# A change to a kernel

A Trainium2 kernel in raw Bass. Each change is traced through the code before it is run; then its result is given, and at the end why.

## The inputs

From the reference program:

~~~python
kernel_name = 'mk_early_fusion_d2_tok_img1024_r4_b6b0b3'
~~~

The reference program's inputs, by name, type and shape:

~~~text
x: float32 [32, 3, 96, 96]
txt: float32 [32, 32, 256]
L0_tok_ln1_g: float32 [768]
L0_tok_ln1_b: float32 [768]
L0_tok_W_proj: float32 [768, 256]
L0_tok_b_proj: float32 [256]
L0_tok_ln2_g: float32 [256]
L0_tok_ln2_b: float32 [256]
L0_tok_cls_token: float32 [1, 1, 256]
L0_tok_pos_emb: float32 [1, 37, 256]
L0_attn_w_qkv: float32 [256, 768]
L0_attn_w_proj: float32 [256, 256]
L0_attn_b_proj: float32 [256]
L0_ffn_Wr: float32 [256, 8]
L0_ffn_W1: float32 [8, 256, 1024]
L0_ffn_W2: float32 [8, 1024, 256]
L1_attn_weight: float32 [4096, 256]
L1_ffn_clip_x: float32 [1]
L1_ffn_clip_down: float32 [1]
L1_ffn_w_gate: float32 [704, 256]
L1_ffn_w_up: float32 [704, 256]
L1_ffn_w_down: float32 [256, 704]
~~~

## The kernel

This version passes the check below. Parts that the changes do not touch are left out, as marked.

~~~python
from contextlib import ExitStack
import concourse.bass as bass
from concourse import mybir
F32 = mybir.dt.float32
F32R = mybir.dt.float32r
BF16 = mybir.dt.bfloat16
I32 = mybir.dt.int32
U32 = mybir.dt.uint32
ALU = mybir.AluOpType
ACT = mybir.ActivationFunctionType
X = mybir.AxisListType.X
EPS = 1e-5
NB = 32
NPT = 36
NT = 69
D = 256
NH = 16
HD = D // NH
HP = 32
PAIRS = NB // 2
SIDE = 6
PIX = 16
ROWS = 3 * PIX
NE = 8
CAP = NB * NT // NE
# ... lines 26 to 36 left out
        def _(sp):
            for s in used:
                sp.sem_clear(s)
def tokens(nc, k, ins):
    with ExitStack() as ctx:
        sb = lambda n, s, d=F32: ctx.enter_context(nc.sbuf_tensor(n, s, d))
        used = []
        sem = lambda n: used.append(ctx.enter_context(nc.semaphore(n))) or used[-1]
        img = [sb("img_hi", [128, ROWS, 96]), sb("img_lo", [64, ROWS, 96])]
        size = [128, 64]
        xn = [sb("xn_hi", [128, SIDE, ROWS * PIX]), sb("xn_lo", [64, SIDE, ROWS * PIX])]
# ... lines 48 to 56 left out
        st = [sb(f"tok_st{g}", [size[g], SIDE, 2, 6]) for g in range(2)]
        mv = [sb(f"tok_mv{g}", [size[g], SIDE, 2]) for g in range(2)]
        rs = [sb(f"tok_rs{g}", [size[g], SIDE]) for g in range(2)]
        xt = [sb(f"tok_xt{i}", [128, 6, 384]) for i in range(2)]
        zt = sb("tok_zt", [128, 2, NB, NPT])
        st2 = sb("tok_st2", [NPT, NB, 6])
        mv2 = sb("tok_mv2", [NPT, NB, 2])
# ... lines 64 to 66 left out
        s_w = sem("s_tok_w")
# ... lines 68 to 72 left out
        s_st = sem("s_tok_stats")
        s_mv = sem("s_tok_meanvar")
        s_ve = sem("s_tok_vareps")
        s_rs = sem("s_tok_rstd")
# ... lines 77 to 79 left out
        s_z = sem("s_tok_z")
        s_ze = sem("s_tok_z_evacuated")
        s_zt = sem("s_tok_z_tokens")
        s_st2 = sem("s_tok_stats2")
        s_mv2 = sem("s_tok_meanvar2")
        s_ve2 = sem("s_tok_vareps2")
        s_rs2 = sem("s_tok_rstd2")
        s_zn = sem("s_tok_zn")
        zero = sb("zero", [92, 6 * D])
        s_zero = sem("s_zero")
        bk = k.bank
        block = ctx.enter_context(nc.Block())
# ... lines 92 to 242 left out
    sb = lambda n, s, d=F32: ctx.enter_context(nc.sbuf_tensor(n, s, d))
# ... lines 244 to 272 left out
        sb = lambda n, s, d=F32: ctx.enter_context(nc.sbuf_tensor(n, s, d))
        used = []
        sem = lambda n: used.append(ctx.enter_context(nc.semaphore(n))) or used[-1]
        two = lambda n, s, d=F32: [sb(f"{n}{i}", s, d) for i in range(2)]
        four = lambda n, s, d=F32: [sb(f"{n}{i}", s, d) for i in range(4)]
        H = k.H
        st = two("at_st", [NT, 2, 6])
        mv = two("at_mv", [NT, 2, 2])
        rs = two("at_rs", [NT, 2])
# ... lines 282 to 293 left out
        s_st, s_mv, s_ve, s_rs, s_hn = (sem(f"s_at_{n}") for n in ("stats", "meanvar", "vareps", "rstd", "hn"))
# ... lines 295 to 297 left out
        s_S, s_mx, s_sub, s_exp, s_sum, s_rc, s_nrm = (
            sem(f"s_at_{n}") for n in ("scores", "max", "sub", "exp", "sum", "recip", "norm"))
        s_T, s_te, s_PV, s_xa, s_xd, s_hb = (
            sem(f"s_at_{n}") for n in ("turned", "turned_sb", "pv", "out_by_act", "out_by_dve", "bias"))
# ... lines 302 to 305 left out
        LAST = PAIRS - 1
        HT, Q, K, V, PROJ, BACK = range(6)
# ... lines 308 to 343 left out
        block = ctx.enter_context(nc.Block())
# ... lines 345 to 383 left out
            def turn(i, q, u):
                n = unit(i, q, u)
                pe.wait_ge(s_nrm, n + 1)
                if not (isinstance(n, int) and n == 0):
                    pe.wait_ge(s_te, n)
                for h in range(8):
                    x = pe.transpose(tb[0:NT, h // 4, NT * (h % 4):NT * (h % 4) + NT],
                                     eb[u][:, NT * h:NT * h + NT], k.ident[0:NT, 0:NT])
                x.then_inc(s_T, 1)
# ... lines 393 to 467 left out
            def turned(i, q, u):
                act.wait_ge(s_T, unit(i, q, u) + 1)
                copy(ets[u % 2][:].rearrange("p (c t) -> p c t", c=2), tb[0:NT, :, 0:CW]).then_inc(s_te, 1)
# ... lines 471 to 620 left out
def route(nc, k, ins):
    G = 4
    with ExitStack() as ctx:
        sb = lambda n, s, d=F32: ctx.enter_context(nc.sbuf_tensor(n, s, d))
        used = []
        sem = lambda n: used.append(ctx.enter_context(nc.semaphore(n))) or used[-1]
        two = lambda n, s, d=F32: [sb(f"{n}{i}", s, d) for i in range(2)]
# ... lines 628 to 632 left out
        st = two("rt_st", [NT, G, 6])
        mv = two("rt_mv", [NT, G, 2])
        rs = two("rt_rs", [NT, G])
        xm = two("rt_x", [NT, G, D])
        xT = two("rt_xT", [128, 2, G * NT])
# ... lines 638 to 640 left out
        ix = sb("rt_expert", [NT, G])
# ... lines 642 to 648 left out
        sl = two("rt_slot", [NT, G], U32)
        se = sb("rt_sum", [NT, G])
        s_w, s_c, s_st, s_ve, s_rs, s_x = (sem(f"s_rt_{n}") for n in ("w", "const", "stats", "vareps", "rstd", "x"))
        s_T, s_xT, s_lg, s_ch, s_dl, s_e = (
            sem(f"s_rt_{n}") for n in ("turned", "xT", "logits", "step", "less", "exp"))
        s_oh, s_rk, s_sl = (sem(f"s_rt_{n}") for n in ("onehot", "rank", "slot"))
        s_sc = [sem(f"s_rt_scattered{i}") for i in range(2)]
# ... lines 656 to 665 stand in the diff
                sp.wait_ge(s_sc[q], 16 * G * GN // 2)
        @block.tensor
        def _(pe):
            def group(i, q):
                n = i * 2 + q
                pe.wait_ge(s_x, n + 1)
                if not (isinstance(i, int) and i == 0 and q == 0):
                    pe.wait_ge(s_xT, n)
# ... lines 674 to 679 left out
                for j in range(G):
                    for c in range(2):
                        x = pe.matmul(bk[2 + q][0:NT, NE * j:NE * j + NE], xT[q][:, c, NT * j:NT * j + NT],
# ... lines 683 to 685 left out
                o = bk[4 + q][0:NT, 0:G * NE]
                pe.matmul(o, tri[:], oh[q][:].rearrange("p g e -> p (g e)"), start=True, stop=False)
                pe.matmul(o, ones[:], seen[q][:].rearrange("p g e -> p (g e)"), start=False,
                          stop=True).then_inc(s_rk, 1)
# ... lines 690 to 698 stand in the diff
                n = i * 2 + q
                act.wait_ge(s_T, n + 1)
                act.activation(xT[q][:], k.ps[:, 0:2, 0:G * NT], ACT.Copy).then_inc(s_xT, 1)
                act.wait_ge(s_dl, n + 1)
# ... lines 703 to 711 stand in the diff
                pool.wait_ge(s_ve, i * 2 + (q + 1))
                pool.tensor_tensor(rs[q][:], rs[q][:], k.mhalf[0:NT, 0:G], ALU.pow).then_inc(s_rs, 1)
            def scatter(i, q):
                pool.wait_ge(s_sl, i * 2 + (q + 1))
                pool.sem_inc(k.s_hold, 1)
                for j in range(G):
# ... lines 718 to 723 stand in the diff
            pool.wait_ge(s_c, 2)
# ... lines 725 to 743 left out
        def _(dve):
# ... lines 745 to 765 left out
                def step(x):
                    n[0] += 1
                    x.then_inc(s_ch, 1)
                    dve.wait_ge(s_ch, i * (2 * STEPS) + (q * STEPS + n[0]))
# ... lines 770 to 824 left out
            ln_stats(0, 1)
# ... lines 826 to 831 stand in the diff
    clear(nc, used)
def expert_weights(sp, k, ins, e, q):
    pick = lambda n: ins[n][bass.ds(e, 1), :, :].rearrange("a r c -> (a r) c")
    sp.dma_start(k.w1[q][:], pick("L0_ffn_W1").rearrange("(c p) f -> p c f", p=128)).then_inc(k.s_w1[q], 16)
    sp.dma_start(k.w2[q][:], pick("L0_ffn_W2").rearrange("(f p) d -> p f d", p=128)).then_inc(k.s_w2[q], 16)
def experts(nc, k, ins):
    R, J = 92, 3
    NF = FF // 128
    with ExitStack() as ctx:
        sb = lambda n, s, d=F32: ctx.enter_context(nc.sbuf_tensor(n, s, d))
        sem = lambda n: ctx.enter_context(nc.semaphore(n))
        two = lambda n, s, d=F32: [sb(f"{n}{i}", s, d) for i in range(2)]
        xe = two("ex_x", [R, J, D])
        xT = two("ex_xT", [128, 2, CAP])
# ... lines 846 to 852 left out
        s_T, s_xT, s_h, s_y, s_yT, s_B, s_ye = (
            sem(f"s_ex_{n}") for n in ("turned", "xT", "hidden", "y", "yT", "back", "y_sb"))
        s_hs = [sem("s_ex_h_by_act"), sem("s_ex_h_by_dve")]
        s_out = [sem(f"s_ex_out{i}") for i in range(2)]
        bk = k.bank
        LAST = NE // 2 - 1
# ... lines 859 to 861 left out
        block = ctx.enter_context(nc.Block())
        @block.gpsimd
        def _(pool):
            tied_weights(nc, k, ins, pool, wst, s_win, s_whi, s_wlo)
        @block.sync
        def _(sp):
            def load(i, q):
                if not (isinstance(i, int) and i == 0):
                    sp.wait_ge(s_T, i * 2 + (q - 1))
                sp.dma_start(xe[q][:], pick(xd, i * 2 + q)).then_inc(s_xe[q], 16)
            def weights(i, q):
# ... lines 873 to 890 left out
            def turn(i, q):
                n = i * 2 + q
                pe.wait_ge(s_xe[q], i * 16 + 16)
                if not (isinstance(i, int) and i == 0 and q == 0):
                    pe.wait_ge(s_xT, n)
                for c in range(2):
                    for j in range(J):
                        x = pe.transpose(bk[c][:, R * j:R * j + R], xe[q][:, j, 128 * c:128 * c + 128],
                                         k.ident[0:R, 0:R])
                x.then_inc(s_T, 1)
# ... lines 901 to 947 left out
        def _(act):
            def expert(i, q):
                n = i * 2 + q
                for f in range(0, NF, 2):
                    act.wait_ge(s_h, n * NF + f + 1)
                    act.activation(hid[q][:, f, :], bk[2][:, 0:CAP], ACT.Relu).then_inc(s_hs[0], 1)
                act.wait_ge(s_y, n + 1)
                act.activation(yT[q][:], k.ps[:, 4:6, 0:CAP], ACT.Copy).then_inc(s_yT, 1)
            with act.Fori(0, NE // 2) as i:
                expert(i, 0)
                expert(i, 1)
# ... lines 959 to 983 left out
def tied_weights(nc, k, ins, pool, wst, s_in, s_hi, s_lo):
    w = ins["L1_attn_weight"].rearrange("(h c p) e -> p h c e", c=2, p=128)
    def load(g):
        pool.dma_start(wst[g % 2][:], w[:, 4 * g:4 * g + 4]).then_inc(s_in[g % 2], 16)
    load(0)
    load(1)
    for g in range(4):
        flat = lambda t: t.rearrange("p h c e -> p (h c e)")
        hi, lo, src = flat(k.wlh[:, 4 * g:4 * g + 4]), flat(k.wll[:, 4 * g:4 * g + 4]), flat(wst[g % 2][:])
# ... lines 993 to 1000 left out
def tied_attention(nc, k, ins):
    with ExitStack() as ctx:
        sb = lambda n, s, d=F32: ctx.enter_context(nc.sbuf_tensor(n, s, d))
        used = []
        sem = lambda n: used.append(ctx.enter_context(nc.semaphore(n))) or used[-1]
        two = lambda n, s, d=F32: [sb(f"{n}{i}", s, d) for i in range(2)]
# ... lines 1007 to 1009 left out
        st = sb("ta_st", [NT, 2, 6])
        mv = sb("ta_mv", [NT, 2, 2])
        rs = sb("ta_rs", [NT, 2])
        xn = two("ta_x", [NT, 2, D])
# ... lines 1014 to 1025 left out
        s_z, s_sl, s_row, s_st, s_mv, s_ve, s_rs, s_xn = (
            sem(f"s_ta_{n}") for n in ("zeroed", "slot", "row_added", "stats", "mv", "vareps", "rstd", "x"))
        s_yg = [sem(f"s_ta_rows{p}") for p in range(2)]
        s_xh, s_xl, s_F, s_yT = (sem(f"s_ta_{n}") for n in ("xhi", "xlo", "front", "yT"))
        s_yd, s_S, s_exp, s_sum, s_rc, s_nrm, s_T, s_ah, s_al = (
            sem(f"s_ta_{n}") for n in ("ydiag", "scores", "exp", "sum", "recip", "norm", "turned", "at_hi", "at_lo"))
        s_av, s_oh, s_ol = (sem(f"s_ta_{n}") for n in ("av", "o_hi", "o_lo"))
        s_W0 = sem("s_ta_first_half_by_w")
# ... lines 1034 to 1039 stand in the diff
        wb = [k.bank[6], k.bank[7]]
        QUADS = NB // 4
        LAST = QUADS - 1
        zero = lambda n: isinstance(n, int) and n == 0
        def later(Q, u, d):
            if u + d < 8:
                return Q, u + d
            if isinstance(Q, int) and Q == LAST:
# ... lines 1048 to 1056 left out
        block = ctx.enter_context(nc.Block())
# ... lines 1058 to 1086 left out
            def turn(Q, u):
                n = unit(Q, u)
                pe.wait_ge(s_nrm, n + 1)
                if not zero(n):
                    pe.wait_ge(s_al, n)
                for h in range(8):
                    x = pe.transpose(tb[0:NT, h // 4, NT * (h % 4):NT * (h % 4) + NT],
                                     eb[u % 4][:, NT * h:NT * h + NT], k.ident[0:NT, 0:NT])
                x.then_inc(s_T, 1)
# ... lines 1096 to 1185 left out
            def turned(Q, u):
                act.wait_ge(s_T, unit(Q, u) + 1)
                copy(ah[u % 2][:].rearrange("p (c t) -> p c t", c=2), tb[0:NT, :, 0:CW]).then_inc(s_ah, 1)
# ... lines 1189 to 1223 left out
        def _(dve):
# ... lines 1225 to 1260 left out
            def turned(Q, u):
                dve.wait_ge(s_ah, unit(Q, u) + 1)
                r = lambda t: t.rearrange("p (c t) -> p c t", c=2)
                dve.tensor_tensor(r(al[u % 2][:]), tb[0:NT, :, 0:CW], r(ah[u % 2][:]),
                                  ALU.subtract).then_inc(s_al, 1)
            def values(Q, u, c):
# ... lines 1267 to 1269 left out
                dve.tensor_tensor(r(ol), vb[:, :, 0:CW].rearrange("p j (h t) -> p j h t", h=4), r(oh),
                                  ALU.subtract).then_inc(s_ol, 1)
            def add(Q, p):
# ... lines 1273 to 1278 stand in the diff
                    n1 = later(Q, u, 1)
                    if not first and u in (2, 3):
                        add(Q - 1, u - 2)
# ... lines 1282 to 1285 left out
                        ln_apply(Q + 1, (u - 3) // 2)
                    if nxt and u in (1, 3):
# ... lines 1288 to 1302 stand in the diff
                if not zero(Q):
                    pool.wait_ge(s_row, Q * 2 + (p - 1))
                    pool.sem_inc(k.s_hold, 1)
                pool.tensor_copy(sl[p][:], k.slot[:, bass.ds(Q * 4 + 2 * p, 2)]).then_inc(s_sl, 1)
                pool.wait_ge(s_sl, Q * 2 + (p + 1))
                pool.sem_inc(k.s_hold, 1)
                for j in range(2):
                    pool.indirect_dma_start(out=yg[p][j][:], out_offset=None, in_=k.yd[:],
                                            in_offset=bass.IndirectOffsetOnAxis(sl[p][:, j:j + 1], 0),
                                            bounds_check=NE * CAP - 1, oob_is_err=False).then_inc(s_yg[p], 16)
# ... lines 1313 to 1318 stand in the diff
                pool.tensor_tensor(xl[:, v, :], xn[p][:], xh[:, v, :], ALU.subtract).then_inc(s_xl, 1)
            def diagonal(Q, u):
# ... lines 1321 to 1334 left out
            def quad(Q, first, nxt):
                for u in range(8):
# ... lines 1337 to 1343 left out
                    if not first and u == 0:
                        x_low(Q, 1)
                    if nxt and u in (0, 1):
# ... lines 1347 to 1352 stand in the diff
            pool.wait_ge(s_z, 4)
            rows(0, 0)
            rows(0, 1)
            rstd(0, 0)
            rstd(0, 1)
            for u in range(3):
                diagonal(0, u)
            x_low(0, 0)
# ... lines 1361 to 1372 stand in the diff
    GT = G * NT
# ... lines 1374 to 1396 stand in the diff
        ih = sb("ml_ih", [128, 1])
# ... lines 1398 to 1533 stand in the diff
            xq = [c2.enter_context(nc.sbuf_tensor(f"ml_xq{i}", [NT, G, D], F32)) for i in range(2)]
            xb = [c2.enter_context(nc.sbuf_tensor(f"ml_xb{i}", [NT, G, D], BF16)) for i in range(2)]
# ... lines 1536 to 1543 stand in the diff
                def _(pool):
# ... lines 1545 to 1550 stand in the diff
                def _(pe):
                    def group(i, q):
                        n = i * 2 + q
                        pe.wait_ge(s_xb, n + 1)
                        if not (isinstance(i, int) and i == 0 and q == 0):
                            pe.wait_ge(s_xT, n)
# ... lines 1557 to 1583 left out
                def _(act):
                    def whole(i, q):
                        n = i * 2 + q
                        act.wait_ge(s_q2, n + 1)
                        if not (isinstance(i, int) and i == 0):
                            act.wait_ge(s_T, n - 1)
                        act.activation(xb[q][:], xq[q][:], ACT.Identity, bias=magic[0:NT, 0:1]).then_inc(s_xb, 1)
                    def group(i, q, nxt):
# ... lines 1592 to 1598 left out
                        for m in range(MI):
# ... lines 1600 to 1604 left out
                            act.activation(gt[m % 2][0:p, :], bk[2 + m % 2][0:p, 0:GT], ACT.Silu,
                                           scale=sg[0:p, m:m + 1]).then_inc(s_gt, 1)
                            if m == 2 and nxt:
                                whole(*((i, 1) if q == 0 else (i + 1, 0)))
                    act.wait_ge(s_z, 3)
# ... lines 1610 to 1612 left out
                    with act.Fori(1, GN // 2 - 1) as i:
                        group(i, 0, True)
                        group(i, 1, True)
                    group(GN // 2 - 1, 0, True)
                    group(GN // 2 - 1, 1, False)
# ... lines 1618 to 1631 stand in the diff
                            scaled(*((i, 1) if q == 0 else (i + 1, 0)))
                        for m in range(MI):
                            r = n * MI + m
                            p = PART[m]
                            dve.wait_ge(s_up, r + 1)
                            dve.wait_ge(s_gt, r + 1)
                            h = hh[0:p, m, bass.ds(i * (2 * GT) + q * GT, GT)]
                            dve.scalar_tensor_tensor(h, bk[4 + m % 2][0:p, 0:GT], su[0:p, m:m + 1],
                                                     gt[m % 2][0:p, :], ALU.mult, ALU.mult).then_inc(s_h, 1)
                            dve.wait_ge(s_h, r + 1)
                            dve.tensor_reduce(hmx[0:p, bass.ds(r, 1)], h, X, ALU.max,
                                              apply_absolute_value=True).then_inc(s_mx, 1)
# ... lines 1644 to 1659 left out
        with ExitStack() as c2:
# ... lines 1661 to 1663 left out
            magic = c2.enter_context(nc.sbuf_tensor("ml_magic2", [128, 1], F32))
            s_z, s_q1, s_q2, s_hb, s_D, s_dn, s_res = (
                sem(f"s_md_{n}") for n in ("zero", "q1", "q2", "hb", "down", "scaled", "residual"))
# ... lines 1667 to 1669 left out
                def _(sp):
                    with sp.Fori(0, GN) as g:
                        sp.wait_ge(s_res, g + 1)
                        for a, b, c in ((0, NPT, 1), (NPT, NPT + 1, 0), (NPT + 1, NT, NPT + 1)):
                            sp.dma_start(out[bass.ds(g * G, G), c:c + b - a, :].rearrange("b s d -> s b d"),
                                         k.H[a:b, bass.ds(g * G, G), :]).then_inc(s_out, 16)
                    sp.wait_ge(s_out, 48 * GN)
                @block.gpsimd
                def _(pool):
                    pool.memset(magic[:], -ROUND).then_inc(s_z, 1)
                    with pool.Fori(0, GN // 2) as i:
                        for q in range(2):
                            pool.wait_ge(s_dn, i * (2 * G) + (q * G + G))
                            h = k.samples(i * (2 * G) + q * G, G)
                            pool.tensor_tensor(h, h, dn[q][:].rearrange("p j d -> p (j d)"), ALU.add).then_inc(s_res, 1)
# ... lines 1685 to 1695 left out
                    def group(i, q, nxt):
                        if nxt:
                            scaled(*((i, 1) if q == 0 else (i + 1, 0)))
                        if not (isinstance(i, int) and i == 0):
                            dve.wait_ge(s_res, i * 2 + (q - 1))
                        for j in range(G):
                            dve.wait_ge(s_D, i * (2 * G) + (q * G + j + 1))
                            dve.tensor_tensor(dn[q][:, j, :], bk[j % 4][0:NT, 0:D], srow[:], ALU.mult).then_inc(s_dn, 1)
# ... lines 1704 to 1712 left out
                def _(act):
                    act.wait_ge(s_z, 1)
                    def whole(i, q):
                        n = i * 2 + q
                        act.wait_ge(s_q2, n + 1)
                        if not (isinstance(i, int) and i == 0):
                            act.wait_ge(s_D, i * (2 * G) + (q * G - G))
                        act.activation(hb[q][:, :, :, 0:NT].rearrange("p m j t -> p (m j) t"),
                                       hq[q][:].rearrange("p m (j t) -> p (m j) t", j=G), ACT.Identity,
                                       bias=magic[:, 0:1]).then_inc(s_hb, 1)
                    whole(0, 0)
                    whole(0, 1)
                    with act.Fori(1, GN // 2) as i:
                        whole(i, 0)
                        whole(i, 1)
                @block.tensor
                def _(pe):
                    def group(i, q):
                        pe.wait_ge(s_hb, i * 2 + (q + 1))
                        for j in range(G):
                            if not (isinstance(i, int) and i == 0 and q == 0):
                                pe.wait_ge(s_dn, i * (2 * G) + (q * G + j - G + 1))
                            for m in range(MI):
                                p = PART[m]
                                x = pe.matmul(bk[j % 4][0:NT, 0:D], hb[q][0:p, m, j, 0:NT], wdT[0:p, m, :],
                                              start=(m == 0), stop=(m == MI - 1))
                            x.then_inc(s_D, 1)
                    group(0, 0)
                    group(0, 1)
                    with pe.Fori(1, GN // 2) as i:
                        group(i, 0)
                        group(i, 1)
def build(nc, ins, out, stages):
    with ExitStack() as ctx:
        sb = lambda n, s, d=F32: ctx.enter_context(nc.sbuf_tensor(n, s, d))
        sem = lambda n: ctx.enter_context(nc.semaphore(n))
        k = Shared()
        k.ps = ctx.enter_context(nc.psum_tensor("ps", [128, 8, 512], F32))
        k.bank = [k.ps[:, b, :] for b in range(8)]
        k.H = sb("H", [NT, NB, D])
        k.sample = lambda b: k.H[:, bass.ds(b, 1), :].rearrange("p a d -> p (a d)")
        k.samples = lambda b, n: k.H[:, bass.ds(b, n), :].rearrange("p a d -> p (a d)")
        k.ident = sb("ident", [128, 128])
        k.mhalf = sb("minus_half", [128, 8])
        k.mask = sb("head_mask", [128, 8])
        k.sem = sem
        k.s_go = sem("s_constants")
        k.s_hold = sem("s_waits_held")
        constants(nc, k, sem)
        k.slot = sb("slot", [NT, NB], U32)
        k.gate = sb("gate", [NT, NB])
# ... lines 1764 to 1769 stand in the diff
        if stages > 1:
            attention(nc, k, ins)
        attn.close()
        if stages > 2:
            with ExitStack() as tied:
                k.wlh = tied.enter_context(nc.sbuf_tensor("tied_w_hi", [128, NH, 2, D], F32R))
                k.wll = tied.enter_context(nc.sbuf_tensor("tied_w_lo", [128, NH, 2, D], F32R))
# ... lines 1777 to 1810 left out
        def _(sp):
            for a, b, c in ((0, NPT, 1), (NPT, NPT + 1, 0), (NPT + 1, NT, NPT + 1)):
                sp.dma_start(out[:, c:c + b - a, :].rearrange("b s d -> s b d"), k.H[a:b, :, :]).then_inc(s_out, 16)
            sp.wait_ge(k.s_xd0, k.xd0)
            sp.wait_ge(s_out, 48)
# ... lines 1816 to 1835 left out
~~~

## The check

Each version is built for the chip and then run in the instruction-level simulator with its race detector on. The run must end, and the outputs must be finite and agree with the reference within bounds. A version can fail by a data race, a semaphore race, a deadlock, NaN or inf, wrong values, a read of memory that it has not written, or a refusal by the build. The simulator fills memory that was never written with NaN and refuses most reads of bytes that still belong to an earlier tile. The race detector takes semaphore waits and drains, with what follows from them, as order. Queue order serves between TensorE's matmuls and transposes, except in the row-tile case below; on another engine it does not order a compute instruction's write after an earlier compute instruction's read, whatever the distance. It also counts as data races, when nothing orders them, two engines on one PSUM bank and 32-partition quadrant, reads included; two matmuls from different row tiles of one tiling mode into one bank and quadrant; and two Pool instructions in which different Q7 cores both read or both write the same 16 partitions, the cores being counted from each operand's start partition. A wait on an engine's compute instruction covers its earlier compute instructions. Most reads of SBUF or PSUM bytes last written under another tensor's name are refused, padding included.

## Change 1, to the kernel above

~~~diff
--- before.py
+++ after.py
@@ -656,10 +656,12 @@
         bk = k.bank
         GN = NB // G
         STEPS = 18
+        weights = MlpWeights(nc, k, ins, ctx, sem)
         block = ctx.enter_context(nc.Block())
         @block.sync
         def _(sp):
             sp.dma_start(wr[:], ins["L0_ffn_Wr"].rearrange("(c p) e -> p c e", p=128)).then_inc(s_w, 16)
+            weights.load(sp)
             for e in range(2):
                 expert_weights(sp, k, ins, e, e)
             for q in range(2):
@@ -690,9 +692,12 @@
             pe.wait_ge(s_w, 16)
             group(0, 0)
             group(0, 1)
-            with pe.Fori(1, GN // 2) as i:
+            with pe.Fori(1, GN // 2 - 1) as i:
                 group(i, 0)
                 group(i, 1)
+            weights.turn(pe)
+            group(GN // 2 - 1, 0)
+            group(GN // 2 - 1, 1)
         @block.scalar
         def _(act):
             def group(i, q):
@@ -703,9 +708,14 @@
                 act.activation(dl[q][:], dl[q][:], ACT.Exp).then_inc(s_e, 1)
             group(0, 0)
             group(0, 1)
-            with act.Fori(1, GN // 2) as i:
+            weights.whole(act)
+            with act.Fori(1, GN // 2 - 1) as i:
                 group(i, 0)
                 group(i, 1)
+            weights.turned(act)
+            group(GN // 2 - 1, 0)
+            group(GN // 2 - 1, 1)
+            weights.sigmoid(act)
         @block.gpsimd
         def _(pool):
             def rstd(i, q):
@@ -718,6 +728,7 @@
                     pool.indirect_dma_start(out=k.xd[:], out_offset=bass.IndirectOffsetOnAxis(sl[q][:, j:j + 1], 0),
                                             in_=xm[q][:, j, :], in_offset=None, bounds_check=NE * CAP - 1,
                                             oob_is_err=False).then_inc(s_sc[q], 16)
+            weights.pads(pool)
             pool.memset(ones[:], 1.0)
             pool.memset(tri[:], 1.0).then_inc(s_c, 1)
             pool.iota(lane_i[:], pattern=[[0, G], [1, NE]], base=0, channel_multiplier=0).then_inc(s_c, 1)
@@ -826,6 +837,7 @@
             ln_apply(0, 0)
             dve.wait_ge(s_c, 5)
             groups(0, True)
+            weights.scales(dve)
             with dve.Fori(1, GN // 2 - 1) as i:
                 groups(i, True)
             groups(GN // 2 - 1, False)
@@ -1034,6 +1046,11 @@
         s_Wg = sem("s_ta_group_by_w")
         s_wT = [sem(f"s_ta_wT{e}") for e in range(2)]
         s_B, s_add = sem("s_ta_back"), sem("s_ta_added")
+        st2 = sb("ta_st2", [NT, 2, 6])
+        mv2 = sb("ta_mv2", [NT, 2, 2])
+        y2 = sb("ta_y2", [NT, 2, D])
+        s_st2, s_mv2, s_ve2, s_rs2, s_y2, s_mx, s_z2 = (
+            sem(f"s_ta_next_{n}") for n in ("stats", "mv", "vareps", "rstd", "y", "max", "zeroed"))
         sc = k.ps[:, 0:2, :]
         tb = k.ps[:, 2:4, :]
         vb = k.ps[:, 4:6, :]
@@ -1273,6 +1290,33 @@
                 dve.wait_ge(s_B, Q * 2 + (p + 1))
                 h = k.samples(Q * 4 + 2 * p, 2)
                 dve.tensor_tensor(h, h, vb[0:NT, 0, :], ALU.add).then_inc(s_add, 1)
+            def next_stats(Q, p):
+                m = Q * 2 + (p + 1)
+                dve.wait_ge(s_add, m)
+                dve.sem_inc(k.s_hold, 1)
+                for j in range(2):
+                    x = dve.bn_stats(st2[:, j, :], k.sample(Q * 4 + (2 * p + j)))
+                x.then_inc(s_st2, 1)
+                dve.wait_ge(s_st2, m)
+                dve.sem_inc(k.s_hold, 1)
+                for j in range(2):
+                    x = dve.bn_aggr(mv2[:, j, :], st2[:, j, :])
+                x.then_inc(s_mv2, 1)
+                dve.wait_ge(s_mv2, m)
+                dve.tensor_scalar(k.rs[:, bass.ds(Q * 4 + 2 * p, 2)], mv2[:, :, 1], EPS, None, ALU.add)
+                dve.tensor_copy(k.mv[:, bass.ds(Q * 4 + 2 * p, 2), :].rearrange("p a s -> p (a s)"),
+                                mv2[:].rearrange("p a s -> p (a s)")).then_inc(s_ve2, 1)
+            def next_max(Q, p):
+                m = Q * 2 + (p + 1)
+                dve.wait_ge(s_rs2, m)
+                for j in range(2):
+                    b = Q * 4 + (2 * p + j)
+                    x = dve.tensor_scalar(y2[:, j, :], k.sample(b), k.mv[:, bass.ds(b, 1), 0],
+                                          k.rs[:, bass.ds(b, 1)], ALU.subtract, ALU.mult)
+                x.then_inc(s_y2, 1)
+                dve.wait_ge(s_y2, m)
+                dve.tensor_reduce(k.amx[0:NT, bass.ds(Q * 4 + 2 * p, 2)], y2[:], X, ALU.max,
+                                  apply_absolute_value=True).then_inc(s_mx, 1)
             def quad(Q, first, nxt):
                 for u in range(8):
                     turned(Q, u)
@@ -1288,15 +1332,24 @@
                         add_rows(Q + 1, (u - 1) // 2)
                     if nxt and u in (2, 4):
                         ln_stats(Q + 1, (u - 2) // 2)
+                    if not first and u in (4, 6):
+                        next_stats(Q - 1, (u - 4) // 2)
+                    if not first and u in (5, 7):
+                        next_max(Q - 1, (u - 5) // 2)
                     values(Q, u, 1)
+            dve.memset(k.amx[:], 0.0).then_inc(s_z2, 1)
+            dve.wait_ge(s_z2, 1)
             for p in range(2):
                 add_rows(0, p)
                 ln_stats(0, p)
                 ln_apply(0, p)
             sums(0, 0)
             all_quads(dve, quad)
-            add(LAST, 0)
-            add(LAST, 1)
+            for p in range(2):
+                add(LAST, p)
+                next_stats(LAST, p)
+            for p in range(2):
+                next_max(LAST, p)
         @block.gpsimd
         def _(pool):
             def rows(Q, p):
@@ -1313,6 +1366,10 @@
             def rstd(Q, p):
                 pool.wait_ge(s_ve, Q * 2 + (p + 1))
                 pool.tensor_tensor(rs[:], rs[:], k.mhalf[0:NT, 0:2], ALU.pow).then_inc(s_rs, 1)
+            def next_rstd(Q, p):
+                pool.wait_ge(s_ve2, Q * 2 + (p + 1))
+                v = k.rs[:, bass.ds(Q * 4 + 2 * p, 2)]
+                pool.tensor_tensor(v, v, k.mhalf[0:NT, 0:2], ALU.pow).then_inc(s_rs2, 1)
             def x_low(Q, p):
                 pool.wait_ge(s_xh, Q * 2 + (p + 1))
                 v = slice(2 * p, 2 * p + 2)
@@ -1347,6 +1404,8 @@
                         rows(Q + 1, u)
                     if nxt and u in (2, 4):
                         rstd(Q + 1, (u - 2) // 2)
+                    if not first and u in (4, 6):
+                        next_rstd(Q - 1, (u - 4) // 2)
             for p in range(2):
                 for j in range(2):
                     pool.memset(yg[p][j][:], 0.0).then_inc(s_z, 1)
@@ -1361,12 +1420,125 @@
             x_low(0, 1)
             norm(0, 0)
             all_quads(pool, quad)
+            next_rstd(LAST, 0)
+            next_rstd(LAST, 1)
     clear(nc, used)
 QMAX = 127.0
 ROUND = 1.5 * 2.0 ** 23
 FI = 704
 MI = (FI + 127) // 128
 PART = [min(128, FI - 128 * m) for m in range(MI)]
+def mlp_tables(nc, k, sb, sem):
+    k.identb = sb("ml_ident", [128, 128], BF16)
+    k.wgT = sb("ml_wgT", [128, 2, FI], BF16)
+    k.wuT = sb("ml_wuT", [128, 2, FI], BF16)
+    k.wdT = sb("ml_wdT", [128, MI, D], BF16)
+    k.sg = sb("ml_sg", [128, MI])
+    k.su = sb("ml_su", [128, MI])
+    k.srow = sb("ml_srow", [NT, D])
+    k.sig = sb("ml_sig", [128, 2])
+    k.mv = sb("ml_mv", [NT, NB, 2])
+    k.rs = sb("ml_rs", [NT, NB])
+    k.amx = sb("ml_amx", [128, NB])
+class MlpWeights:
+    def __init__(self, nc, k, ins, ctx, sem):
+        sb = lambda n, s, d=F32: ctx.enter_context(nc.sbuf_tensor(n, s, d))
+        self.k, self.ins = k, ins
+        self.wg, self.wu = sb("mw_g", [128, MI, D]), sb("mw_u", [128, MI, D])
+        self.wd = sb("mw_d", [128, 2, FI])
+        self.wgb, self.wub = sb("mw_gb", [128, MI, D], BF16), sb("mw_ub", [128, MI, D], BF16)
+        self.wdb = sb("mw_db", [128, 2, FI], BF16)
+        self.sd = sb("mw_sd", [128, 2])
+        self.inv = sb("mw_inv", [128, 2 * MI + 2])
+        self.clip = sb("mw_clip", [128, 2])
+        self.magic = sb("mw_magic", [128, 2])
+        (self.s_w, self.s_z, self.s_id, self.s_ch, self.s_inv, self.s_r, self.s_q, self.s_T, self.s_e,
+         self.s_clip) = (sem(f"s_mw_{n}") for n in ("loaded", "zero", "ident", "step", "inverse", "rounded",
+                                                    "whole", "turned", "sb", "clip"))
+    def load(self, sp):
+        sp.wait_ge(self.s_z, 2)
+        for w, n in ((self.wg, "w_gate"), (self.wu, "w_up")):
+            src = self.ins[f"L1_ffn_{n}"]
+            sp.dma_start(w[:, 0:MI - 1, :], src[0:128 * (MI - 1), :]
+                         .rearrange("(m p) d -> p m d", p=128)).then_inc(self.s_w, 16)
+            sp.dma_start(w[0:PART[-1], MI - 1, :], src[128 * (MI - 1):FI, :]).then_inc(self.s_w, 16)
+        sp.dma_start(self.wd[:], self.ins["L1_ffn_w_down"].rearrange("(c p) i -> p c i", p=128)).then_inc(self.s_w, 16)
+        for j, n in enumerate(("x", "down")):
+            sp.dma_start(self.clip[:, j:j + 1], self.ins[f"L1_ffn_clip_{n}"].rearrange("(a b) -> a b", a=1)
+                         .broadcast_to([128, 1])).then_inc(self.s_clip, 16)
+    def pads(self, pool):
+        pool.memset(self.wg[:, MI - 1, :], 1.0).then_inc(self.s_z, 1)
+        pool.memset(self.wu[:, MI - 1, :], 1.0).then_inc(self.s_z, 1)
+        pool.memset(self.magic[:, 0:1], ROUND).then_inc(self.s_z, 1)
+        pool.memset(self.magic[:, 1:2], -ROUND).then_inc(self.s_z, 1)
+        pool.tensor_copy(self.k.identb[:], self.k.ident[:]).then_inc(self.s_id, 1)
+    def scales(self, dve):
+        k = self.k
+        dve.wait_ge(self.s_w, 80)
+        for w, s in ((self.wg, k.sg), (self.wu, k.su), (self.wd, self.sd)):
+            x = dve.tensor_reduce(s[:], w[:], X, ALU.max, apply_absolute_value=True)
+        x.then_inc(self.s_ch, 1)
+        dve.wait_ge(self.s_ch, 1)
+        for s in (k.sg, k.su, self.sd):
+            x = dve.tensor_scalar(s[:], s[:], 1.0 / QMAX, None, ALU.mult)
+        x.then_inc(self.s_ch, 1)
+        dve.wait_ge(self.s_ch, 2)
+        dve.reciprocal(self.inv[:, 0:MI], k.sg[:])
+        dve.reciprocal(self.inv[:, MI:2 * MI], k.su[:])
+        dve.reciprocal(self.inv[:, 2 * MI:2 * MI + 2], self.sd[:]).then_inc(self.s_inv, 1)
+    def sigmoid(self, act):
+        act.wait_ge(self.s_clip, 32)
+        act.activation(self.k.sig[:], self.clip[:], ACT.Sigmoid)
+    def whole(self, act):
+        act.wait_ge(self.s_inv, 1)
+        act.wait_ge(self.s_z, 4)
+        for w, o, m in ((self.wg, 0, MI), (self.wu, MI, MI), (self.wd, 2 * MI, 2)):
+            for j in range(m):
+                x = act.activation(w[:, j, :], w[:, j, :], ACT.Identity, bias=self.magic[:, 0:1],
+                                   scale=self.inv[:, o + j:o + j + 1])
+            x.then_inc(self.s_r, 1)
+        act.wait_ge(self.s_r, 3)
+        for w, b in ((self.wg, self.wgb), (self.wu, self.wub), (self.wd, self.wdb)):
+            act.activation(b[:].rearrange("p m d -> p (m d)"), w[:].rearrange("p m d -> p (m d)"), ACT.Identity,
+                           bias=self.magic[:, 1:2]).then_inc(self.s_q, 1)
+    def turn(self, pe):
+        k, bkb = self.k, [b.bitcast(BF16) for b in self.k.bank]
+        pe.wait_ge(self.s_id, 1)
+        pe.wait_ge(self.s_q, 3)
+        for t, b in enumerate((self.wgb, self.wub)):
+            if t:
+                pe.wait_ge(self.s_e, t)
+            for c in range(2):
+                for m in range(MI):
+                    x = pe.transpose(bkb[6 + c][:, 128 * m:128 * m + PART[m]],
+                                     b[0:PART[m], m, 128 * c:128 * c + 128],
+                                     k.identb[0:PART[m], 0:PART[m]])
+            x.then_inc(self.s_T, 1)
+        pe.wait_ge(self.s_e, 2)
+        for m in range(MI):
+            for c in range(2):
+                o = D * (m % 4) + 128 * c
+                x = pe.transpose(bkb[6 + m // 4][0:PART[m], o:o + 128],
+                                 self.wdb[:, c, 128 * m:128 * m + PART[m]], k.identb[:])
+        x.then_inc(self.s_T, 1)
+        pe.wait_ge(self.s_e, 3)
+        for c in range(2):
+            x = pe.matmul(k.bank[6][0:NT, 128 * c:128 * c + 128], self.sd[:, c:c + 1].broadcast_to([128, NT]),
+                          k.ident[:], start=True, stop=True)
+        x.then_inc(self.s_T, 1)
+    def turned(self, act):
+        k, bkb = self.k, [b.bitcast(BF16) for b in self.k.bank]
+        for t, w in enumerate((k.wgT, k.wuT)):
+            act.wait_ge(self.s_T, t + 1)
+            for c in range(2):
+                x = act.activation(w[:, c, :], bkb[6 + c][:, 0:FI], ACT.Copy)
+            x.then_inc(self.s_e, 1)
+        act.wait_ge(self.s_T, 3)
+        act.activation(k.wdT[:, 0:4, :].rearrange("p m d -> p (m d)"), bkb[6][:, 0:4 * D], ACT.Copy)
+        act.activation(k.wdT[:, 4, :], bkb[7][:, 0:D], ACT.Copy)
+        act.activation(k.wdT[0:PART[-1], 5, :], bkb[7][0:PART[-1], D:2 * D], ACT.Copy).then_inc(self.s_e, 1)
+        act.wait_ge(self.s_T, 4)
+        act.activation(k.srow[:], k.bank[6][0:NT, 0:D], ACT.Copy)
 def mlp(nc, k, ins, out):
     G = 4
     GN = NB // G
@@ -1374,23 +1546,11 @@
     with ExitStack() as ctx:
         sb = lambda n, s, d=F32: ctx.enter_context(nc.sbuf_tensor(n, s, d))
         sem = lambda n: ctx.enter_context(nc.semaphore(n))
-        two = lambda n, s, d=F32: [sb(f"{n}{i}", s, d) for i in range(2)]
-        identb = sb("ml_ident", [128, 128], BF16)
-        wgT = sb("ml_wgT", [128, 2, FI], BF16)
-        wuT = sb("ml_wuT", [128, 2, FI], BF16)
-        wdT = sb("ml_wdT", [128, MI, D], BF16)
-        sg = sb("ml_sg", [128, MI])
-        su = sb("ml_su", [128, MI])
-        sd = sb("ml_sd", [128, 2])
-        srow = sb("ml_srow", [NT, D])
-        clip = sb("ml_clip", [128, 2])
-        sig = sb("ml_sig", [128, 2])
-        amx = sb("ml_amx", [128, NB])
+        identb, wgT, wuT, wdT, sg, su, srow, sig = k.identb, k.wgT, k.wuT, k.wdT, k.sg, k.su, k.srow, k.sig
         gmx = sb("ml_gmx", [128, 1])
         amax = sb("ml_amax", [128, 1])
         sx = sb("ml_sx", [128, 1])
         ix = sb("ml_ix", [128, 1])
-        xn = sb("ml_x", [NT, NB, D])
         hh = sb("ml_h", [128, MI, NB * NT])
         hmx = sb("ml_hmx", [128, GN * MI])
         sh = sb("ml_sh", [128, 1])
@@ -1398,136 +1558,21 @@
         bk = k.bank
         bkb = [b.bitcast(BF16) for b in bk]
         with ExitStack() as c2:
-            wg = c2.enter_context(nc.sbuf_tensor("ml_wg", [128, MI, D], F32))
-            wu = c2.enter_context(nc.sbuf_tensor("ml_wu", [128, MI, D], F32))
-            wd = c2.enter_context(nc.sbuf_tensor("ml_wd", [128, 2, FI], F32))
-            wgb = c2.enter_context(nc.sbuf_tensor("ml_wgb", [128, MI, D], BF16))
-            wub = c2.enter_context(nc.sbuf_tensor("ml_wub", [128, MI, D], BF16))
-            wdb = c2.enter_context(nc.sbuf_tensor("ml_wdb", [128, 2, FI], BF16))
-            inv = c2.enter_context(nc.sbuf_tensor("ml_inv", [128, 2 * MI + 2], F32))
-            s_w, s_z, s_id, s_ch, s_q, s_T, s_e, s_clip = (
-                sem(f"s_mw_{n}") for n in ("loaded", "zero", "ident", "step", "whole", "turned", "sb", "clip"))
-            with nc.Block() as block:
-                @block.sync
-                def _(sp):
-                    sp.wait_ge(s_z, 2)
-                    for w, n in ((wg, "w_gate"), (wu, "w_up")):
-                        src = ins[f"L1_ffn_{n}"]
-                        sp.dma_start(w[:, 0:MI - 1, :], src[0:128 * (MI - 1), :]
-                                     .rearrange("(m p) d -> p m d", p=128)).then_inc(s_w, 16)
-                        sp.dma_start(w[0:PART[-1], MI - 1, :], src[128 * (MI - 1):FI, :]).then_inc(s_w, 16)
-                    sp.dma_start(wd[:], ins["L1_ffn_w_down"].rearrange("(c p) i -> p c i", p=128)).then_inc(s_w, 16)
-                    for j, n in enumerate(("x", "down")):
-                        sp.dma_start(clip[:, j:j + 1], ins[f"L1_ffn_clip_{n}"].rearrange("(a b) -> a b", a=1)
-                                     .broadcast_to([128, 1])).then_inc(s_clip, 16)
-                @block.gpsimd
-                def _(pool):
-                    pool.memset(wg[:, MI - 1, :], 1.0).then_inc(s_z, 1)
-                    pool.memset(wu[:, MI - 1, :], 1.0).then_inc(s_z, 1)
-                    pool.tensor_copy(identb[:], k.ident[:]).then_inc(s_id, 1)
-                @block.vector
-                def _(dve):
-                    n = [0]
-                    def step(x):
-                        n[0] += 1
-                        x.then_inc(s_ch, 1)
-                        dve.wait_ge(s_ch, n[0])
-                    dve.wait_ge(s_w, 80)
-                    for w, s in ((wg, sg), (wu, su), (wd, sd)):
-                        x = dve.tensor_reduce(s[:], w[:], X, ALU.max, apply_absolute_value=True)
-                    step(x)
-                    for s in (sg, su, sd):
-                        x = dve.tensor_scalar(s[:], s[:], 1.0 / QMAX, None, ALU.mult)
-                    step(x)
-                    dve.reciprocal(inv[:, 0:MI], sg[:])
-                    dve.reciprocal(inv[:, MI:2 * MI], su[:])
-                    step(dve.reciprocal(inv[:, 2 * MI:2 * MI + 2], sd[:]))
-                    for w, o, m in ((wg, 0, MI), (wu, MI, MI), (wd, 2 * MI, 2)):
-                        for j in range(m):
-                            x = dve.tensor_scalar(w[:, j, :], w[:, j, :], inv[:, o + j:o + j + 1], ROUND,
-                                                  ALU.mult, ALU.add)
-                    step(x)
-                    for w, b in ((wg, wgb), (wu, wub), (wd, wdb)):
-                        dve.tensor_scalar(b[:].rearrange("p m d -> p (m d)"), w[:].rearrange("p m d -> p (m d)"),
-                                          ROUND, QMAX, ALU.subtract, ALU.min).then_inc(s_q, 1)
-                @block.tensor
-                def _(pe):
-                    pe.wait_ge(s_id, 1)
-                    pe.wait_ge(s_q, 3)
-                    for w, b, o in ((wg, wgb, 0), (wu, wub, 2)):
-                        for c in range(2):
-                            for m in range(MI):
-                                x = pe.transpose(bkb[o + c][:, 128 * m:128 * m + PART[m]],
-                                                 b[0:PART[m], m, 128 * c:128 * c + 128],
-                                                 identb[0:PART[m], 0:PART[m]])
-                        x.then_inc(s_T, 1)
-                    for m in range(MI):
-                        for c in range(2):
-                            o = D * (m % 4) + 128 * c
-                            x = pe.transpose(bkb[4 + m // 4][0:PART[m], o:o + 128],
-                                             wdb[:, c, 128 * m:128 * m + PART[m]], identb[:])
-                    x.then_inc(s_T, 1)
-                    for c in range(2):
-                        x = pe.matmul(bk[6][0:NT, 128 * c:128 * c + 128], sd[:, c:c + 1].broadcast_to([128, NT]),
-                                      k.ident[:], start=True, stop=True)
-                    x.then_inc(s_T, 1)
-                @block.scalar
-                def _(act):
-                    act.wait_ge(s_clip, 32)
-                    act.activation(sig[:], clip[:], ACT.Sigmoid)
-                    for t, (w, o) in enumerate(((wgT, 0), (wuT, 2))):
-                        act.wait_ge(s_T, t + 1)
-                        for c in range(2):
-                            act.activation(w[:, c, :], bkb[o + c][:, 0:FI], ACT.Copy)
-                    act.wait_ge(s_T, 3)
-                    act.activation(wdT[:, 0:4, :].rearrange("p m d -> p (m d)"), bkb[4][:, 0:4 * D], ACT.Copy)
-                    act.activation(wdT[:, 4, :], bkb[5][:, 0:D], ACT.Copy)
-                    act.activation(wdT[0:PART[-1], 5, :], bkb[5][0:PART[-1], D:2 * D], ACT.Copy)
-                    act.wait_ge(s_T, 4)
-                    act.activation(srow[:], bk[6][0:NT, 0:D], ACT.Copy)
-        with ExitStack() as c2:
-            st = c2.enter_context(nc.sbuf_tensor("ml_st", [NT, NB, 6], F32))
-            mv = c2.enter_context(nc.sbuf_tensor("ml_mv", [NT, NB, 2], F32))
-            rs = c2.enter_context(nc.sbuf_tensor("ml_rs", [NT, NB], F32))
-            s_z, s_st, s_mv, s_ve, s_rs, s_x, s_mx, s_g, s_gd = (
-                sem(f"s_ml_{n}") for n in
-                ("zero", "stats", "meanvar", "vareps", "rstd", "x", "max", "gmax", "scale"))
+            s_g, s_gd, s_i = (sem(f"s_ml_{n}") for n in ("gmax", "over_partitions", "inverse"))
             with nc.Block() as block:
                 @block.vector
                 def _(dve):
-                    with dve.Fori(0, NB) as b:
-                        dve.bn_stats(st[:, bass.ds(b, 1), :].rearrange("p a s -> p (a s)"), k.sample(b)).then_inc(s_st, 1)
-                    dve.wait_ge(s_st, NB)
-                    for b in range(NB):
-                        x = dve.bn_aggr(mv[:, b, :], st[:, b, :])
-                    x.then_inc(s_mv, 1)
-                    dve.wait_ge(s_mv, 1)
-                    dve.tensor_scalar(rs[:], mv[:, :, 1], EPS, None, ALU.add).then_inc(s_ve, 1)
-                    dve.memset(amx[:], 0.0).then_inc(s_z, 1)
-                    dve.wait_ge(s_z, 1)
-                    dve.wait_ge(s_rs, NB // 8)
-                    with dve.Fori(0, NB) as b:
-                        x1 = xn[:, bass.ds(b, 1), :].rearrange("p a d -> p (a d)")
-                        dve.tensor_scalar(x1, k.sample(b), mv[:, bass.ds(b, 1), 0], rs[:, bass.ds(b, 1)],
-                                          ALU.subtract, ALU.mult).then_inc(s_x, 1)
-                    with dve.Fori(0, GN) as g:
-                        dve.wait_ge(s_x, g * G + G)
-                        dve.tensor_reduce(amx[0:NT, bass.ds(g * G, G)], xn[:, bass.ds(g * G, G), :], X, ALU.max,
-                                          apply_absolute_value=True).then_inc(s_mx, 1)
-                    dve.wait_ge(s_mx, GN)
-                    dve.tensor_reduce(gmx[:], amx[:], X, ALU.max).then_inc(s_g, 1)
+                    dve.tensor_reduce(gmx[:], k.amx[:], X, ALU.max).then_inc(s_g, 1)
                     dve.wait_ge(s_gd, 1)
                     dve.scalar_tensor_tensor(sx[:], amax[:], 1.0 / QMAX, sig[:, 0:1], ALU.mult, ALU.mult).then_inc(s_g, 1)
                     dve.wait_ge(s_g, 2)
-                    dve.reciprocal(ix[:], sx[:])
+                    dve.reciprocal(ix[:], sx[:]).then_inc(s_i, 1)
                     dve.tensor_scalar(sg[:], sg[:], sx[:, 0:1], None, ALU.mult)
                     dve.tensor_scalar(su[:], su[:], sx[:, 0:1], None, ALU.mult)
+                    dve.wait_ge(s_i, 1)
+                    dve.tensor_scalar(k.rs[:], k.rs[:], ix[0:NT, 0:1], None, ALU.mult)
                 @block.gpsimd
                 def _(pool):
-                    pool.wait_ge(s_ve, 1)
-                    for j in range(NB // 8):
-                        v = rs[:, 8 * j:8 * j + 8]
-                        pool.tensor_tensor(v, v, k.mhalf[0:NT, :], ALU.pow).then_inc(s_rs, 1)
                     pool.wait_ge(s_g, 1)
                     pool.partition_all_reduce(amax[:], gmx[:], 128, bass.bass_isa.ReduceOp.max).then_inc(s_gd, 1)
         with ExitStack() as c2:
@@ -1536,8 +1581,8 @@
             xT = [c2.enter_context(nc.sbuf_tensor(f"ml_xT{i}", [128, 2, GT], BF16)) for i in range(2)]
             gt = [c2.enter_context(nc.sbuf_tensor(f"ml_gt{i}", [128, GT], F32)) for i in range(2)]
             magic = c2.enter_context(nc.sbuf_tensor("ml_magic", [128, 1], F32))
-            s_z, s_q1, s_q2, s_xb, s_T, s_xT, s_gate, s_up, s_gt, s_h, s_mx, s_g, s_gd = (
-                sem(f"s_mg_{n}") for n in ("zero", "q1", "q2", "xb", "turned", "xT", "gate", "up", "silu", "h", "max",
+            s_z, s_q0, s_q1, s_q2, s_xb, s_T, s_xT, s_gate, s_up, s_gt, s_h, s_mx, s_g, s_gd = (
+                sem(f"s_mg_{n}") for n in ("zero", "scaled", "clipped", "rounded", "xb", "turned", "xT", "gate", "up", "silu", "h", "max",
                                            "gmax", "scale"))
             with nc.Block() as block:
                 @block.gpsimd
@@ -1545,6 +1590,18 @@
                     pool.memset(hmx[:], 0.0).then_inc(s_z, 1)
                     pool.memset(hh[:, MI - 1, :], 0.0).then_inc(s_z, 1)
                     pool.memset(magic[:], -ROUND).then_inc(s_z, 1)
+                    def rounded(i, q):
+                        n = i * 2 + q
+                        v = xq[q][:].rearrange("p j d -> p (j d)")
+                        pool.wait_ge(s_q0, n + 1)
+                        pool.sem_inc(k.s_hold, 1)
+                        pool.tensor_scalar(v, v, QMAX, -QMAX - 1.0, ALU.min, ALU.max).then_inc(s_q1, 1)
+                        pool.wait_ge(s_q1, n + 1)
+                        pool.sem_inc(k.s_hold, 1)
+                        pool.tensor_scalar(v, v, ROUND, None, ALU.add).then_inc(s_q2, 1)
+                    with pool.Fori(0, GN // 2) as i:
+                        rounded(i, 0)
+                        rounded(i, 1)
                     pool.wait_ge(s_g, 1)
                     pool.partition_all_reduce(amax[:], gmx[:], 128, bass.bass_isa.ReduceOp.max).then_inc(s_gd, 1)
                 @block.tensor
@@ -1618,14 +1675,13 @@
                 @block.vector
                 def _(dve):
                     def scaled(i, q):
-                        n = i * 2 + q
                         if not (isinstance(i, int) and i == 0):
-                            dve.wait_ge(s_xb, n - 1)
-                        x4 = xn[:, bass.ds(i * (2 * G) + q * G, G), :].rearrange("p j d -> p (j d)")
-                        v = xq[q][:].rearrange("p j d -> p (j d)")
-                        dve.tensor_scalar(v, x4, ix[0:NT, 0:1], QMAX, ALU.mult, ALU.min).then_inc(s_q1, 1)
-                        dve.wait_ge(s_q1, n + 1)
-                        dve.tensor_scalar(v, v, -QMAX - 1.0, ROUND, ALU.max, ALU.add).then_inc(s_q2, 1)
+                            dve.wait_ge(s_xb, i * 2 + (q - 1))
+                        for j in range(G):
+                            b = i * (2 * G) + (q * G + j)
+                            x = dve.tensor_scalar(xq[q][:, j, :], k.sample(b), k.mv[:, bass.ds(b, 1), 0],
+                                                  k.rs[:, bass.ds(b, 1)], ALU.subtract, ALU.mult)
+                        x.then_inc(s_q0, 1)
                     def group(i, q, nxt):
                         n = i * 2 + q
                         if nxt:
@@ -1764,6 +1820,7 @@
         k.xd = nc.dram_tensor("expert_rows", (NE * CAP, D), F32).ap()
         k.yd = nc.dram_tensor("expert_outputs", (NE * CAP, D), F32).ap()
         k.s_xd0 = sem("s_table_zeroed")
+        mlp_tables(nc, k, sb, sem)
         attn = ExitStack()
         attention_tables(nc, k, attn)
         tokens(nc, k, ins)
~~~

### Trace

1. The hunks in order.
- Route allocates `MlpWeights` (buffers `mw_*`, ten `s_mw_*` semaphores); SP gains `weights.load`.
- PE and ACT peel the last trip of their loops, adding `turn`, `whole`, `turned` and `sigmoid`. Pool gains `pads`, DVE gains `scales`. Banks 6 and 7 are used.
- Tied attention gains `st2`, `mv2`, `y2`, seven semaphores, `next_stats`, `next_max` and `next_rstd`, with calls in `quad` and after `all_quads`.
- `mlp_tables` puts the `ml_*` tables on `k` for the whole build.
- `mlp` loses its weight and statistics blocks. `ix` is folded into `k.rs`, and clipping and rounding move to Pool through `s_q0`, `s_q1`, `s_q2`.

2. Route, load order. Can a DMA land before the pad memset? `sp.wait_ge(self.s_z, 2)` needs the two memsets of `wg` and `wu`, which are Pool's first two increments. The later ones come from the same engine. Five loads give 80, and DVE waits for all 80. Two clip loads give 32, and ACT waits for 32.

3. Route, does `whole` deadlock? ACT stops on `s_inv` after group (0,1). DVE reaches `scales` after `groups(0, True)`, whose printed ACT needs are groups (0,0) and (0,1), already queued. PE in trip 1 then needs `s_xT` from ACT, which comes after `whole`. GN//2 is 4, so the loop runs i = 1, 2 and the peeled trip is 3 on both engines. PE `turn` needs `s_q` 3 (before ACT's loop) and `s_e` 1, 2, 3 from `turned`, which ACT reaches after group (2,1); PE has already supplied that group. The cycle is not there in the printed lines; DVE's group body is left out.

4. Route, data. `whole` overwrites `w` after DVE's reduces: `s_ch` then `s_inv` lies between. `magic` has `s_z` 4. The second pass waits `s_r` 3, and PE waits `s_q` 3; `sd` reaches PE through `s_inv` and `s_q`. All of these are ordered.

5. Route, PSUM. The printed group code uses banks 0-1, 2+q and 4+q. `turn` fills banks 6 and 7 with 704 bf16 columns (1408 bytes), and the second weight waits `s_e` 1. The down weight puts m = 0..3 in bank 6 (2048 bytes) and m = 4, 5 in bank 7. The fp32 matmul into bank 6 waits `s_e` 3, set by ACT's last copy, which covers the two before it. `sig` and `srow` are written before the block ends, and `used` collects the new semaphores for `clear`.

6. `mlp`. Does the new split keep `xq` ordered? DVE writes `xq[q]` and adds to `s_q0`; Pool waits n+1, clips, waits `s_q1`, adds ROUND and increments `s_q2`; ACT waits `s_q2` n+1. DVE's refill of the slot waits `s_xb` i*2+q-1: at i = 1, q = 0 that is 1, so group 0 has been read by ACT, hence also by Pool. At i = 3, q = 1 it is 6, group 5, same slot 1. The name list has 14 entries for 14 targets. `k.rs` is scaled after `s_i`; H is only read until the down phase. The result is (x-mean)*(rstd*ix), a rounding difference only.

7. Tied, first bytes. `k.amx` is zeroed over 128 partitions with `s_z2` waited, so `gmx` reads written bytes. `k.mv` and `k.rs` columns are written by `next_stats`, those of `k.rs` are raised by Pool after `s_ve2`, and both are read after `s_rs2`.

8. Tied, `st2` and `mv2` reuse. Inside `quad`, the order at Q is next_stats(Q-1,0) at u=4, next_max(Q-1,0) at u=5, next_stats(Q-1,1) at u=6, next_max(Q-1,1) at u=7. `mv2` is read before `s_ve2`, and `next_max` waits `s_rs2`, which follows `s_ve2`. In the tail (LAST = 7), `next_stats(7,0)` and `next_stats(7,1)` have `add(7,1)` between. Is `mv2` overwritten under a read? With p = 1, DVE waits `s_add` 16 and `s_st2` 16, both from DVE instructions issued after the copy out of `mv2`; a wait covers the earlier ones. That closes.

9. Tied, `y2` reuse. The writer is `x = dve.tensor_scalar(y2[:, j, :], ...)` and the reader `dve.tensor_reduce(..., y2[:], ...).then_inc(s_mx, 1)`. No printed line waits on `s_mx`. In a middle quad, the reduce at u=5 is followed at u=6 by waits on `s_st2` and `s_mv2`, raised by later DVE instructions, so the reduce is covered before u=7 writes. After u=7, the next write of `y2` lies past further `next_stats` waits. The loop is ordered.

10. The tail differs: `for p in range(2): next_max(LAST, p)`. The DVE sequence is wait `s_rs2` 15; two tensor_scalar into `y2`; wait `s_y2` 15; tensor_reduce reading `y2`; wait `s_rs2` 16; two tensor_scalar into `y2`. Does `s_rs2` 16 follow from the reduce? It comes from Pool's `next_rstd(LAST, 1)`, which waits only `s_ve2` 16, raised in `next_stats(LAST, 1)`, before either `next_max`. So it can be met before the first reduce starts. `s_y2` 15 covers the writes, not the reduce. Nothing orders the second pair of writes after the read of the same [69, 2, 256] bytes.

11. Does DVE's own queue serve? Among compute instructions, the check grants queue order only between TensorE's matmuls and transposes, except in the row-tile case; a later compute instruction's write after an earlier one's read on DVE needs a wait or drain. The Trainium skill describes a DRAIN after each Vector operation as a start-to-start gap, but warns that it is no data-visibility fence. No explicit drain is printed there.

12. Correction to step 8: with NB = 32, QUADS is 8 and m for (7,0) is 15, for (7,1) is 16, as used. The reasoning stands.

13. Weighing: the route and mlp changes close on their waits, the left-out DVE body aside. The `y2` overwrite in the tail is met on every run, since it depends on no schedule for its missing order. A space refusal cannot be formed from the printed totals. The forecast is a data race on `ta_y2` between the LAST pair's first reduce and second normalisation.

Verdict before the run: it fails with a data race (chance of passing: 8 in 100).

### Result

The version failed with a data race.

~~~text
RaceCondition: Single-core race (core 0)
WRITE(ta_y2) without proper synchronization with prior op READ(ta_y2) which is DVE instruction #1722, but this WRITE is only synchronized with DVE instructions through #1721.
Prior Instruction I-6728 : DVE TensorReduce wait:S[s_ta_next_y]>=15 out=[dt.float32@ml_amx_set+28:[[32, 69], [1, 2]]] in=[dt.float32@ta_y2_set:[[512, 69], [256, 2], [1, 256]]] op=AluOpType.max axis=AxisListType.X apply_absolute_value=True  update:S[s_ta_next_max]++1
Current Instruction I-6730 : DVE TensorScalarPtr wait:S[s_ta_next_rstd]>=16 out=[dt.float32@ta_y2_set:[[512, 69], [1, 256]]] in=[dt.float32@H_set+7680:[[8192, 69], [1, 256]], dt.float32@ml_mv_set+60:[[64, 69], [2, 1]], dt.float32@ml_rs_set+30:[[32, 69], [1, 1]]] op0=AluOpType.subtract reverse0=False op1=AluOpType.mult reverse1=False apply_transpose=False is_tensor_scalar_addr=False is_scalar_tensor_tensor=False is_tensor_tensor_scan=False negate_second_output=False 
~~~

## Trying a fix

Step 10 found this: prior DVE TensorReduce #1722 reads `ta_y2`, and the TensorScalarPtr waiting for `s_ta_next_rstd` 16 overwrites it, ordered only through #1721. A repair must wait on `s_mx` between the tail's two calls; elsewhere in the loop the order already stands (step 9).

~~~diff
--- before.py
+++ after.py
@@ -1351,4 +1351,5 @@
             for p in range(2):
                 next_max(LAST, p)
+                dve.wait_ge(s_mx, LAST * 2 + (p + 1))
         @block.gpsimd
         def _(pool):
~~~

After `next_max(7, 0)` the fifteenth increment of `s_mx` comes from the reduce itself, so waiting for 15 orders its read before the second pair of writes; the last wait, for 16, is met by the last reduce. No buffer or semaphore is added. The remaining risk is a fault in `mlp` that the race hid; its handovers through `s_q0`, `s_q1`, `s_q2` and `s_xb` close in the printed lines, so a pass is likely. Chance of passing: 87 in 100.

The patched version passed the check.

The run confirms that the wait for `s_mx` 15 cures the race and that no further fault shows in the check; the patched version was not run on a chip. The wait for 16 after the last call adds order that no later write of `y2` needs. The try says that a repair must wait on `s_mx`; that is one way. By the check's rule a drain between the two calls would also give the order, and a second buffer for `y2` would remove the reuse; neither was run. The `mlp` handovers passed only as part of the whole.

## Why change 1 failed

The rule is the check's own: on an engine other than TensorE, queue order does not put a compute instruction's write after an earlier compute instruction's read; a wait or drain must. Before the change `ml_x` gave each sample its own bytes, so no such reuse arose.

Harm on a chip is not run and unclear: the Trainium skill measures stale read-after-write on this engine and calls its queue strict FIFO, while the hazard here is a write after a read.

The trace in hindsight. Step 10 decided it: "`s_y2` 15 covers the writes, not the reduce". Step 9 had already separated the loop from the tail.

Step 12 is headed "Correction to step 8" but alters no number: QUADS is 32 // 4 = 8, and m is 15 and 16.

Step 3 rests partly on DVE's left-out group body, as it says. The patched version's pass settles, for the simulator only, the deadlock doubt there. The space total left open in step 13 was settled before that: the failing version had been built, since its run reached the race.

To carry over. When calls that reuse one buffer come back to back on an engine other than TensorE, as here in a loop's tail, look for a wait or drain that covers the previous call's last read of that buffer; inside the loop, other work between the calls may have supplied it.
